# A change to a kernel

A Trainium2 kernel in raw Bass. Each change is traced through the code before it is run; then its result is given, and at the end why.

## The inputs

From the reference program:

~~~python
kernel_name = 'mk_decoder_postln_d1_seqx_r8_3126d4'
~~~

The reference program's inputs, by name, type and shape:

~~~text
x: float32 [2, 256, 512]
ctx_4096: float32 [2, 512, 512]
L0_attn_w_qkv: float32 [1536, 512]
L0_attn_q_ln_w: float32 [512]
L0_attn_q_ln_b: float32 [512]
L0_attn_k_ln_w: float32 [512]
L0_attn_k_ln_b: float32 [512]
L0_attn_w_out: float32 [512, 512]
L0_xattn_x1_scale: float32 [1]
L0_xattn_x1_zp: float32 [1]
L0_xattn_x2_scale: float32 [1]
L0_xattn_x2_zp: float32 [1]
L0_ffn_W_base: float32 [512, 512]
L0_ffn_b_base: float32 [512]
L0_ffn_W_router: float32 [8, 512]
L0_ffn_A: float32 [8, 16, 512]
L0_ffn_B: float32 [8, 512, 16]
~~~

## The kernel

This version passes the check below. Parts that the changes do not touch are left out, as marked.

~~~python
import numpy as np
import concourse.bass as bass
from concourse import mybir
from contextlib import ExitStack
P = 128
B, S, D = 2, 256, 512
TILES = B * S // P
QT = S // P
KT = D // P
H = 32
DH = D // H
PARTS = 6
PR = PARTS * DH
AUG = 32
HG = 8
NG = H // HG
VW = 32
E = 8
R = 16
ER = E * R
CTX = 512
CT = CTX // P
CLIP = 8.0
EPS = 1e-5
LORA_SCALE = 2.0
MASKED = -1e30
# ... lines 27 to 36 stand in the diff
    return [(k, k == t) for k in range(t - t % QT, t + 1)]
def build(nc, xT, xrow, wqkvT, ln, woT, ctx4, scal, wbT, arT, loraB, identf, identb, maskc, kaug, qaug, mcols, iota, out):
    fp32, bf16, u32 = mybir.dt.float32, mybir.dt.bfloat16, mybir.dt.uint32
# ... lines 40 to 42 left out
    ctx = ExitStack()
    with ctx:
        def sb(name, shape, dt=fp32):
            return ctx.enter_context(nc.sbuf_tensor(name, shape, dt))
        def pb(name, shape, dt=fp32):
            return ctx.enter_context(nc.psum_tensor(name, shape, dt))
        def sem(name):
            return ctx.enter_context(nc.semaphore(name))
# ... lines 51 to 55 left out
        ctx_s = sb("ctx_s", [P, CT, D])
        q2_s = sb("q2_s", [P, 2, CT, D], bf16)
        wb_s = sb("wb_s", [P, KT, D])
        ar_s = sb("ar_s", [P, KT, E + ER])
        lb_s = sb("lb_s", [ER, D])
        idf = sb("idf", [P, P])
# ... lines 62 to 68 stand in the diff
        inv_s = sb("inv_s", [P, 2])
        s12 = sb("s12", [P, 1])
        kaa = sb("kaa", [P, 1])
        halfs = sb("halfs", [P, 2])
        kst = sb("kst", [P, QT, H, P], bf16)
        qst = sb("qst", [P, 2, H, P], bf16)
        vaug = sb("vaug", [P, TILES, H, VW])
# ... lines 76 to 79 left out
        st6 = sb("st6", [P, 2, 6])
        mv = sb("mv", [P, 2, 2, 2])
# ... lines 82 to 115 left out
        wsel = sb("wsel", [P, 2, E])
        hw = sb("hw", [P, E, R])
        hwT = sb("hwT", [P, P])
        G = [pb(f"G{i}", [P, D]) for i in range(2)]
# ... lines 120 to 130 stand in the diff
            if st == "E":
# ... lines 132 to 151 stand in the diff
        s_full, s_free = [sem(f"s_full{i}") for i in range(2)], [sem(f"s_free{i}") for i in range(2)]
        ld_x = [sem(f"ld_x{t}") for t in range(TILES)]
        ld_w = [sem(f"ld_w{j}") for j in range(3)]
        names = ("ln id mask kaug qaug mcols xrow wo ctx scal wb ar lb iota").split()
        ld = {n: sem("ld_" + n) for n in names}
        prod = ("const_ready lin_ready v_ready st_ready mv_ready ve_ready rstd_ready n1_ready n2_ready c1_ready r_ready c2_ready "
                "c3_ready stack_ready vones qaug_ready max_ready m1 m2 m3 m4 mT_ready maug_ready exp_ready pv_done "
                "o_ready rsum_ready att_ready attT_ready r1_ready stl_ready mvl_ready vel_ready rsl_ready x1_ready "
                "qd1 qd2 qd3 q1_ready rowsum_ready arq_ready q1T_ready col_ready t1_ready r2_ready x2_ready "
                "xb_ready x2T_ready lg_ready top_ready idx_ready idxf_ready dl_ready ex_ready den_ready w_ready w0_ready w1_ready "
# ... lines 162 to 167 stand in the diff
            def load(dst, src, signal):
                sp.dma_start(dst, src).then_inc(signal, 16)
            load(xT_s[:, 0, :, :], xT[0], ld_x[0])
            load(scal_s[:, :], scal, ld["scal"])
            for j in range(3):
                load(wqkv_s[:, j, :, :], wqkvT[j], ld_w[j])
            load(ln_s[:, :, :], ln, ld["ln"])
# ... lines 175 to 181 stand in the diff
                load(mtok[:, t, :, :], mcols[t % QT], ld["mcols"])
            for t in range(2, TILES):
                load(xT_s[:, t, :, :], xT[t], ld_x[t])
            load(iota_s[:, :], iota, ld["iota"])
            load(x_s[:, :, :], xrow, ld["xrow"])
            load(wo_s[:, :, :], woT, ld["wo"])
            load(ctx_s[:, :, :], ctx4[0], ld["ctx"])
# ... lines 189 to 202 stand in the diff
                    nblk[t, g, k] = n
# ... lines 204 to 213 stand in the diff
                slot, n = use
                if n > 1:
                    pe.wait_ge(free[slot], n - 1)
                return slot
            def done(free, use):
                pe.wait_ge(free[use[0]], use[1])
            def project(bank, lhs, rhs, kts, stop=True):
# ... lines 221 to 229 stand in the diff
                    project(G[i][:, :], xT_s[:, t, :, :], wqkv_s[:, j, :, :], KT).then_inc(g_full[i], 1)
# ... lines 231 to 239 stand in the diff
                            last = nc.tensor.transpose(tb[0:PR, c * P:(c + 1) * P], stk[:, j, g * HG + c, :], idb[:, :])
                        last.then_inc(t_full[i], 1)
            def stage_c(t):
                qt = t % QT
                per = HG // (1 + qt)
# ... lines 245 to 251 stand in the diff
                for u in range(H // per):
                    i = begin(s_full, s_free, suse["C", t, u])
# ... lines 254 to 263 left out
                    last.then_inc(s_full[i], 1)
                pe.wait_ge(s["m4"], t + 1)
                i = begin(t_full, t_free, tuse["M", t])
                nc.tensor.transpose(T[i][:, :].bitcast(bf16)[:, 0:P], mtok[:, t, :, :].rearrange("p g c -> p (g c)"),
                                    idb[:, :]).then_inc(t_full[i], 1)
# ... lines 269 to 275 stand in the diff
                        i = begin(s_full, s_free, suse["E", t, g, k])
                        for bank in range(2):
# ... lines 278 to 287 left out
                        last.then_inc(s_full[i], 1)
                def values(g):
# ... lines 290 to 302 left out
                    last.then_inc(s["pv_done"] if g % 2 == 0 else t_full[i], 1)
# ... lines 304 to 308 left out
            def stage_f(t):
                for half in range(2):
                    done(t_free, tuse["E", t, half])
                    i = begin(t_full, t_free, tuse["F", t, half])
# ... lines 313 to 333 stand in the diff
                last.then_inc(g_full[i], 1)
            def stage_g(t):
                pe.wait_ge(s["q1_ready"], t + 1)
                i = begin(t_full, t_free, tuse["G", t])
# ... lines 338 to 345 stand in the diff
                i = begin(t_full, t_free, tuse["H", t])
# ... lines 347 to 356 stand in the diff
                    pe.wait_ge(ld["wb"], 16)
                    pe.wait_ge(ld["lb"], 16)
                i = begin(g_full, g_free, guse["I", t])
                project(G[i][:, :], x2T[:, t % 2, :, :], wb_s, KT, stop=False)
                pe.wait_ge(s["hw_ready"], t + 1)
                j = begin(t_full, t_free, tuse["I", t])
# ... lines 363 to 372 stand in the diff
            def full(sems, use):
                dve.wait_ge(sems[use[0]], use[1])
                return use[0]
            def tile_stats(n, src):
                nc.vector.bn_stats(stl[:, n, :], src).then_inc(s["stl_ready"], 1)
                count["stl"] += 1
                dve.wait_ge(s["stl_ready"], count["stl"])
                nc.vector.bn_aggr(mvl[:, n, :], stl[:, n, :]).then_inc(s["mvl_ready"], 1)
            def normalise(n, dst, src, signal):
                count["rsl"] += 1
                dve.wait_ge(s["rsl_ready"], count["rsl"])
                nc.vector.tensor_scalar(dst, src, mvl[:, n, 0:1], rsl[:, n, 0:1], ALU.subtract, ALU.mult).then_inc(signal, 1)
            count = {"stl": 0, "rsl": 0}
            last_read = []
# ... lines 387 to 405 stand in the diff
                    dve.wait_ge(g_free[i], guse["A", t, j][1])
                    nc.vector.bn_stats(st6[:, j, :], lin[:, j, :]).then_inc(s["st_ready"], 1)
# ... lines 408 to 420 stand in the diff
                    if t == 0:
# ... lines 422 to 439 stand in the diff
                    nc.vector.tensor_tensor(stk[:, j, :, c3at * DH:(c3at + 1) * DH], r,
                                            stk[:, j, :, c2at * DH:(c2at + 1) * DH], ALU.subtract).then_inc(s["c3_ready"], 1)
            def stage_b(t):
                if t >= 2:
                    scores_done(dve, t - 2)
                for g in range(NG):
                    i = full(t_full, tuse["B", t, 1, g])
                    nc.vector.tensor_copy(qst[0:PR, t % 2, g * HG:(g + 1) * HG, :],
                                          T[i][:, :].bitcast(bf16)[0:PR, :].rearrange("p (h q) -> p h q", q=P)).then_inc(t_free[i], 1)
            def stage_c(t):
                qt = t % QT
                per = HG // (1 + qt)
                for u in range(H // per):
                    i = full(s_full, suse["C", t, u])
                    nc.vector.tensor_reduce(mx[:, u * per:(u + 1) * per],
                                            SC[i][:, :].rearrange("p (h k) -> p h k", h=per), AX.X, ALU.max).then_inc(s_free[i], 1)
                dve.wait_ge(s_free[i], suse["C", t, u][1])
                dve.wait_ge(s_free[1 - i], suse["C", t, u - 1][1])
                if t == 0:
                    dve.wait_ge(ld["mcols"], 16 * TILES)
                m_v = mx[:, :].rearrange("p (g c) -> p g c", c=HG)
                d_v = md[:, :].rearrange("p (g c) -> p g c", c=HG)
                nc.vector.tensor_scalar(mtok[:, t, :, 0:HG], m_v, -1.0, None, ALU.mult).then_inc(s["m1"], 1)
                dve.wait_ge(s["m1"], t + 1)
                nc.vector.scalar_tensor_tensor(d_v, m_v, -1.0, mtok[:, t, :, 0:HG], ALU.mult, ALU.subtract).then_inc(s["m2"], 1)
# ... lines 465 to 469 left out
                nc.vector.tensor_copy(mT[:, :], T[i][:, :].bitcast(bf16)[:, 0:P]).then_inc(t_free[i], 1)
                dve.wait_ge(t_free[i], tuse["M", t][1])
# ... lines 472 to 475 left out
            def stage_e(t):
                for half in range(2):
                    i = full(t_full, tuse["E", t, half])
                    if t >= 1:
                        dve.wait_ge(t_full[tuse["F", t - 1, half][0]], tuse["F", t - 1, half][1])
                    nc.vector.tensor_copy(osb[:, half, :], T[i][:, :]).then_inc(t_free[i], 1)
            def stage_f(t):
                for half in range(2):
                    i = full(t_full, tuse["F", t, half])
                    o = T[i][:, :].rearrange("p (h c) -> p h c", c=VW)
# ... lines 486 to 492 stand in the diff
            def stage_o(t):
                i = full(g_full, guse["O", t])
                if t == 0:
                    dve.wait_ge(ld["xrow"], 16)
                r_free()
                nc.vector.tensor_tensor(r1[:, :], G[i][:, :], x_s[:, t, :], ALU.add).then_inc(g_free[i], 1)
                dve.wait_ge(g_free[i], guse["O", t][1])
# ... lines 500 to 502 left out
                nc.vector.tensor_scalar(qd[:, :], x1[:, t, :], inv_s[:, 0:1], scal_s[:, 1:2], ALU.mult, ALU.add).then_inc(s["qd1"], 1)
                dve.wait_ge(s["qd1"], t + 1)
                nc.vector.tensor_scalar(qd[:, :], qd[:, :], QMAX, ROUND, ALU.min, ALU.add).then_inc(s["qd2"], 1)
                dve.wait_ge(s["qd2"], t + 1)
                if t >= 1:
                    dve.wait_ge(s["rowsum_ready"], t)
                    dve.wait_ge(t_full[tuse["G", t - 1][0]], tuse["G", t - 1][1])
                nc.vector.tensor_scalar(q1b[:, :], qd[:, :], ROUND, -(ROUND + CENTRE), ALU.max, ALU.add).then_inc(s["q1_ready"], 1)
                last_read.append((s["q1_ready"], t + 1))
            def stage_s(b):
                if b == 0:
                    z = scal_s[:, :].rearrange("p (a c) -> p a c", c=2)
                    nc.vector.tensor_scalar(a12[:, :], z[:, :, 1], -1.0, CENTRE, ALU.mult, ALU.add).then_inc(s["sc1"], 1)
                    nc.vector.tensor_tensor(s12[:, :], scal_s[:, 0:1], scal_s[:, 2:3], ALU.mult).then_inc(s["sc1"], 1)
                    dve.wait_ge(s["sc1"], 2)
                    nc.vector.tensor_scalar(kaa[:, :], a12[:, 0:1], a12[:, 1:2], float(CTX), ALU.mult, ALU.mult).then_inc(s["sc2"], 1)
# ... lines 519 to 544 stand in the diff
                    dve.wait_ge(s["ex_ready"], t)
                nc.vector.tensor_tensor(dl[:, :], top[:, 1:2], top[:, 0:1], ALU.subtract).then_inc(s["dl_ready"], 1)
                nc.vector.max_index(idx[:, :], top[:, :], lg[:, sl, 0:E]).then_inc(s["idx_ready"], 1)
                dve.wait_ge(s["idx_ready"], t + 1)
                nc.vector.tensor_copy(idxf[:, :], idx[:, 0:2]).then_inc(s["idxf_ready"], 1)
                dve.wait_ge(s["ex_ready"], t + 1)
                nc.vector.tensor_scalar(den[:, :], ex[:, :], 1.0, 1.0 / LORA_SCALE, ALU.add, ALU.mult).then_inc(s["den_ready"], 1)
                dve.wait_ge(s["den_ready"], t + 1)
                nc.vector.reciprocal(w01[:, 0:1], den[:, :]).then_inc(s["w0_ready"], 1)
                dve.wait_ge(s["w0_ready"], t + 1)
                nc.vector.tensor_tensor(w01[:, 1:2], w01[:, 0:1], ex[:, :], ALU.mult).then_inc(s["w1_ready"], 1)
                dve.wait_ge(s["w1_ready"], t + 1)
                dve.wait_ge(s["idxf_ready"], t + 1)
                for j in range(2):
                    nc.vector.tensor_scalar(wsel[:, j, :], iota_s[:, :], idxf[:, j:j + 1], w01[:, j:j + 1],
                                            ALU.is_equal, ALU.mult).then_inc(s["ws0"], 1)
                dve.wait_ge(s["ws0"], 2 * t + 2)
                nc.vector.tensor_tensor(wsel[:, 0, :], wsel[:, 0, :], wsel[:, 1, :], ALU.add).then_inc(s["wsel_ready"], 1)
                dve.wait_ge(s["wsel_ready"], t + 1)
                if t >= 1:
                    dve.wait_ge(t_full[tuse["I", t - 1][0]], tuse["I", t - 1][1])
                nc.vector.tensor_tensor(hw[:, :, :], lg[:, sl, E:E + ER].rearrange("p (e r) -> p e r", r=R),
                                        wsel[:, 0, :].unsqueeze(2).broadcast_to([P, E, R]), ALU.mult).then_inc(s["hw_ready"], 1)
            def stage_i(t):
                i = full(g_full, guse["I", t])
                dve.wait_ge(s["xb_ready"], t + 1)
                r_free()
                nc.vector.tensor_tensor(r3[:, :], G[i][:, :], xb[:, t % 2, :], ALU.add).then_inc(g_free[i], 1)
                dve.wait_ge(g_free[i], guse["I", t][1])
                tile_stats(2, r3[:, :])
# ... lines 575 to 583 stand in the diff
                t, g = exp_tiles[m // NG], m % NG
                if g % 2 == 0:
                    act.wait_ge(s["pv_done"], m // 2 + 1)
                else:
                    full(t_full, tuse["E", t, g // 2])
# ... lines 589 to 596 stand in the diff
                        act.wait_ge(t_full[use[0]], use[1])
                        use = tuse["B", t - 1, j, NG - 2]
                        act.wait_ge(t_full[use[0]], use[1])
                    at = 2 if j == 0 else 0
                    nc.scalar.activation(
# ... lines 602 to 608 stand in the diff
                    nc.scalar.activation(
                        parts[:, :, at:at + step + 1:step, :],
                        res[:, j, :].rearrange("p (h d) -> p h d", d=DH).unsqueeze(2).broadcast_to([P, H, 2, DH]),
                        ACT.Copy).then_inc(s["c2_ready"], 1)
            def stage_b(t):
                if t >= QT:
                    scores_done(act, t - t % QT - 1)
                for g in range(NG):
                    i = full(t_full, tuse["B", t, 0, g])
                    nc.scalar.activation(kst[0:PR, t % QT, g * HG:(g + 1) * HG, :],
                                         T[i][:, :].bitcast(bf16)[0:PR, :].rearrange("p (h q) -> p h q", q=P),
                                         ACT.Copy).then_inc(t_free[i], 1)
            def stage_e(t):
                for g in range(NG):
                    for k in range(len(blocks_of(t))):
                        i = full(s_full, suse["E", t, g, k])
                        n = nblk[t, g, k]
# ... lines 626 to 633 stand in the diff
                nc.scalar.activation(attT[:, :, :].rearrange("p a b -> p (a b)"), T[i][:, :], ACT.Copy).then_inc(t_free[i], 1)
# ... lines 635 to 641 stand in the diff
                    act.wait_ge(s["arq_ready"], t)
                nc.scalar.activation(junk[:, :], q1b[:, :], ACT.Copy, accum_out=rsq[:, :]).then_inc(s["rowsum_ready"], 1)
# ... lines 644 to 649 stand in the diff
                nc.scalar.activation(ex[:, :], dl[:, :], ACT.Exp).then_inc(s["ex_ready"], 1)
            def stage_i(t):
                i = full(t_full, tuse["I", t])
                if t >= 1:
# ... lines 654 to 662 stand in the diff
            scale = DH ** -0.5
            def rstd(dst, tmp, var, n, ready, mid):
                nc.gpsimd.tensor_scalar(tmp, var, EPS, None, ALU.add).then_inc(s[mid], 1)
                count[mid] += 1
                pool.wait_ge(s[mid], count[mid])
# ... lines 668 to 701 stand in the diff
                    pool.wait_ge(g_free[guse["I", t - 2][0]], guse["I", t - 2][1])
                nc.gpsimd.tensor_tensor(xb[:, t % 2, :], x2[:, t, :], ln_s[:, 4, :], ALU.add).then_inc(s["xb_ready"], 1)
# ... lines 704 to 728 stand in the diff
    hi = a.astype(np.float32).astype(bfloat16)
    mid = (a - hi.astype(np.float64)).astype(np.float32).astype(bfloat16)
    lo = (a - hi.astype(np.float64) - mid.astype(np.float64)).astype(np.float32).astype(bfloat16)
    return hi, mid, lo
def constants():
# ... lines 734 to 748 left out
    qaug = np.zeros((AUG, QT, P), dtype=bfloat16)
    qaug[3 * HG:3 * HG + 3] = 1.0
    qaug[3 * HG + 3:3 * HG + 6] = pos.reshape(QT, P)[None]
# ... lines 752 to 757 stand in the diff
    from concourse.bass_utils import run_bass_kernel_spmd as _run
    f = {k: np.asarray(v) for k, v in inputs.items()}
    def rows(w, n):
        return np.ascontiguousarray(w.reshape(-1, P, n).transpose(1, 0, 2))
# ... lines 762 to 770 left out
    scal = np.concatenate([f["L0_xattn_x1_scale"], f["L0_xattn_x1_zp"], f["L0_xattn_x2_scale"], f["L0_xattn_x2_zp"]])
    scal = np.ascontiguousarray(np.broadcast_to(scal, (P, 4)))
# ... lines 773 to 775 left out
    ident, identb, masks, kaug, qaug, mcols, iota = constants()
# ... lines 777 to 787 left out
~~~

## The check

Each version is built for the chip and then run in the instruction-level simulator with its race detector on. The run must end, and the outputs must be finite and agree with the reference within bounds. A version can fail by a data race, a semaphore race, a deadlock, NaN or inf, wrong values, a read of memory that it has not written, or a refusal by the build. The simulator fills memory that was never written with NaN and refuses most reads of bytes that still belong to an earlier tile. The race detector takes semaphore waits and drains, with what follows from them, as order. Queue order serves between TensorE's matmuls and transposes, except in the row-tile case below; on another engine it does not order a compute instruction's write after an earlier compute instruction's read, whatever the distance. It also counts as data races, when nothing orders them, two engines on one PSUM bank and 32-partition quadrant, reads included; two matmuls from different row tiles of one tiling mode into one bank and quadrant; and two Pool instructions in which different Q7 cores both read or both write the same 16 partitions, the cores being counted from each operand's start partition. A wait on an engine's compute instruction covers its earlier compute instructions. Most reads of SBUF or PSUM bytes last written under another tensor's name are refused, padding included.

## Change 1, to the kernel above

~~~diff
--- before.py
+++ after.py
@@ -27,10 +27,10 @@
 QMAX = 255.0
 CENTRE = 128.0
 ROUND = 1.5 * 2.0 ** 23
-ORDER = [("A", 0), ("N", 0), ("A", 1), ("B", 0), ("N", 1), ("C", 0), ("A", 2), ("E", 0), ("B", 1), ("N", 2), ("C", 1),
-         ("F", 0), ("A", 3), ("O", 0), ("E", 1), ("B", 2), ("N", 3), ("C", 2), ("S", 0), ("G", 0), ("F", 1), ("E", 2),
-         ("B", 3), ("C", 3), ("O", 1), ("H", 0), ("G", 1), ("F", 2), ("E", 3), ("I", 0), ("O", 2), ("S", 1), ("H", 1),
-         ("G", 2), ("F", 3), ("I", 1), ("O", 3), ("H", 2), ("G", 3), ("I", 2), ("H", 3), ("I", 3)]
+ORDER = [(w[0], int(w[1]), w[2:]) for w in """
+    A0k N0k A0q N0q A0v A1kqv B0 N1kq C0 A2kqv E0 B1 N2kq C1 F0 Z0 P0 A3kqv O0 E1 B2 N3kq C2 S0 G0 F1 X0 P1 E2 B3 C3
+    O1 H0 G1 R0 F2 Z1 E3 X1 I0 P2 O2 S1 H1 R1 G2 F3 X2 I1 P3 O3 H2 R2 G3 I2 X3 H3 R3 I3
+    """.split()]
 def bank_uses(keys, slots):
     return {key: (i % slots, i // slots + 1) for i, key in enumerate(keys)}
 def blocks_of(t):
@@ -62,7 +62,6 @@
         idb = sb("idb", [P, P], bf16)
         mask_s = sb("mask_s", [P, 2, P], bf16)
         ones_b = sb("ones_b", [P, P], bf16)
-        qaug_s = sb("qaug_s", [P, QT, P], bf16)
         iota_s = sb("iota_s", [P, E])
         scal_s = sb("scal_s", [P, 4])
         a12 = sb("a12", [P, 2])
@@ -120,11 +119,11 @@
         T = [pb(f"T{i}", [P, D]) for i in range(2)]
         SC = [pb(f"SC{i}", [P, 2 * D]) for i in range(2)]
         gkeys, tkeys, skeys = [], [], []
-        for st, t in ORDER:
+        for st, t, which in ORDER:
             if st == "A":
-                gkeys += [("A", t, j) for j in range(3)]
+                gkeys += [("A", t, "kqv".index(c)) for c in which]
             if st == "B":
-                tkeys += [("B", t, j, g) for j in range(2) for g in range(NG)]
+                tkeys += [("B", t, j, g) for g in range(NG) for j in range(2)]
             if st == "C":
                 skeys += [("C", t, g) for g in range(NG * (1 + t % QT))]
                 tkeys += [("M", t)]
@@ -132,20 +131,11 @@
                 tkeys += [("E", t, 0), ("E", t, 1)]
                 skeys += [("E", t, g, k) for g in range(NG) for k in range(len(blocks_of(t)))]
             if st == "F":
-                tkeys += [("F", t, 0), ("F", t, 1), ("FT", t)]
-            if st == "O":
-                gkeys += [("O", t)]
-            if st == "S":
-                gkeys += [("S", t)]
-            if st == "G":
-                tkeys += [("G", t)]
-                gkeys += [("G", t)]
-            if st == "H":
-                tkeys += [("H", t)]
-                gkeys += [("H", t)]
-            if st == "I":
-                gkeys += [("I", t)]
-                tkeys += [("I", t)]
+                tkeys += [("F", t, 0), ("F", t, 1)]
+            if st in "PGHI":
+                tkeys += [(st, t)]
+            if st in "OSXRI":
+                gkeys += [(st, t)]
         guse, tuse, suse = bank_uses(gkeys, 2), bank_uses(tkeys, 2), bank_uses(skeys, 2)
         g_full, g_free = [sem(f"g_full{i}") for i in range(2)], [sem(f"g_free{i}") for i in range(2)]
         t_full, t_free = [sem(f"t_full{i}") for i in range(2)], [sem(f"t_free{i}") for i in range(2)]
@@ -162,6 +152,10 @@
                 "ws0 ws1 wsel_ready hw_ready hwT_ready r3_ready x3_ready out_done inv_ready q2a q2b q2_ready sc1 sc2 "
                 "qk_transposed wt_done lbias").split()
         s = {n: sem(n) for n in prod}
+        def scores_done(eng, t):
+            for g in range(NG - 2, NG):
+                for k in range(len(blocks_of(t))):
+                    eng.wait_ge(s_full[suse["E", t, g, k][0]], suse["E", t, g, k][1])
         block = ctx.enter_context(nc.Block())
         @block.sync
         def _(sp):
@@ -175,7 +169,8 @@
             load(idf[:, :], identf, ld["id"])
             load(idb[:, :], identb, ld["id"])
             load(mask_s[:, :, :], maskc, ld["mask"])
-            load(qaug_s[P - AUG:P, :, :], qaug, ld["qaug"])
+            for t in range(2):
+                load(qst[P - AUG:P, t, :, :], qaug[t % QT], s["qaug_ready"])
             load(xT_s[:, 1, :, :], xT[1], ld_x[1])
             load(kst[P - AUG:P, :, :, :], kaug, ld["kaug"])
             for t in range(TILES):
@@ -189,14 +184,17 @@
             load(ar_s[:, :, :], arT, ld["ar"])
             load(wb_s[:, :, :], wbT, ld["wb"])
             load(lb_s[:, :], loraB, ld["lb"])
-            sp.wait_ge(s["q2_ready"], CT)
+            sp.wait_ge(s["q2_ready"], 1)
             load(ctx_s[:, :, :], ctx4[1], ld["ctx"])
+            for t in range(2, TILES):
+                scores_done(sp, t - 2)
+                load(qst[P - AUG:P, t % 2, :, :], qaug[t % QT], s["qaug_ready"])
             for t in range(TILES):
                 sp.wait_ge(s["x3_ready"], t + 1)
                 sp.dma_start(out[t], x3[:, t, :]).then_inc(s["out_done"], 16)
             sp.wait_ge(s["out_done"], 16 * TILES)
         nblk, grp_of, n, m = {}, [], 0, 0
-        exp_tiles = [t for st, t in ORDER if st == "E"]
+        exp_tiles = [t for st, t, _ in ORDER if st == "E"]
         for t in exp_tiles:
             for g in range(NG):
                 for k in range(len(blocks_of(t))):
@@ -204,10 +202,6 @@
                     grp_of.append(m)
                     n += 1
                 m += 1
-        def scores_done(eng, t):
-            for g in range(NG - 2, NG):
-                for k in range(len(blocks_of(t))):
-                    eng.wait_ge(s_full[suse["E", t, g, k][0]], suse["E", t, g, k][1])
         @block.tensor
         def _(pe):
             def begin(full, free, use):
@@ -221,9 +215,9 @@
                 for kt in range(kts):
                     last = nc.tensor.matmul(bank, lhs[:, kt, :], rhs[:, kt, :], start=kt == 0, stop=stop and kt == kts - 1)
                 return last
-            def stage_a(t):
+            def stage_a(t, which):
                 pe.wait_ge(ld_x[t], 16)
-                for j in range(3):
+                for j in ["kqv".index(c) for c in which]:
                     if t == 0:
                         pe.wait_ge(ld_w[j], 16)
                     i = begin(g_full, g_free, guse["A", t, j])
@@ -231,9 +225,9 @@
             def stage_b(t):
                 if t == 0:
                     pe.wait_ge(ld["id"], 32)
-                for j in range(2):
-                    pe.wait_ge(s["c3_ready"], 2 * t + j + 1)
-                    for g in range(NG):
+                pe.wait_ge(s["c3_ready"], 2 * t + 2)
+                for g in range(NG):
+                    for j in range(2):
                         i = begin(t_full, t_free, tuse["B", t, j, g])
                         tb = T[i][:, :].bitcast(bf16)
                         for c in range(HG):
@@ -245,7 +239,7 @@
                 if t == 0:
                     pe.wait_ge(ld["mask"], 16)
                     pe.wait_ge(ld["kaug"], 16)
-                pe.wait_ge(s["qaug_ready"], t + 1)
+                pe.wait_ge(s["qaug_ready"], 16 * (t + 1))
                 for j in range(2):
                     for g in range(NG):
                         done(t_free, tuse["B", t, j, g])
@@ -269,7 +263,7 @@
             def stage_e(t):
                 pe.wait_ge(s["maug_ready"], t + 1)
                 done(g_free, guse["A", t, 2])
-                pe.wait_ge(s["const_ready"], 1)
+                pe.wait_ge(s["const_ready"], 2)
                 blks = blocks_of(t)
                 def scores(g):
                     for k, (kt, diagonal) in enumerate(blks):
@@ -313,21 +307,22 @@
                     for c in range(4):
                         last = nc.tensor.transpose(T[i][:, c * P:(c + 1) * P], osb[:, half, c * P:(c + 1) * P], idf[:, :])
                     last.then_inc(t_full[i], 1)
+            def stage_p(t):
                 for half in range(2):
                     done(t_free, tuse["F", t, half])
-                i = begin(t_full, t_free, tuse["FT", t])
+                i = begin(t_full, t_free, tuse["P", t])
                 for c in range(KT):
                     last = nc.tensor.transpose(T[i][:, c * P:(c + 1) * P], att[:, c * P:(c + 1) * P], idf[:, :])
                 last.then_inc(t_full[i], 1)
             def stage_o(t):
                 if t == 0:
                     pe.wait_ge(ld["wo"], 16)
-                done(t_free, tuse["FT", t])
+                done(t_free, tuse["P", t])
                 i = begin(g_full, g_free, guse["O", t])
                 project(G[i][:, :], attT, wo_s, KT).then_inc(g_full[i], 1)
             def stage_s(b):
-                pe.wait_ge(s["q2_ready"], CT * (b + 1))
-                pe.wait_ge(s["const_ready"], 1)
+                pe.wait_ge(s["q2_ready"], b + 1)
+                pe.wait_ge(s["const_ready"], 2)
                 i = begin(g_full, g_free, guse["S", b])
                 for kt in range(CT):
                     last = nc.tensor.matmul(G[i][:, :], ones_b[:, :], q2_s[:, b, kt, :], start=kt == 0, stop=kt == CT - 1)
@@ -338,8 +333,9 @@
                 for c in range(KT):
                     last = nc.tensor.transpose(T[i][:, :].bitcast(bf16)[:, c * P:(c + 1) * P], q1b[:, c * P:(c + 1) * P], idb[:, :])
                 last.then_inc(t_full[i], 1)
+            def stage_x(t):
                 done(t_free, tuse["G", t])
-                i = begin(g_full, g_free, guse["G", t])
+                i = begin(g_full, g_free, guse["X", t])
                 project(G[i][:, :], q1T, q2_s[:, t // QT, :, :], CT).then_inc(g_full[i], 1)
             def stage_h(t):
                 pe.wait_ge(s["x2_ready"], t + 1)
@@ -347,10 +343,11 @@
                 for c in range(KT):
                     last = nc.tensor.transpose(T[i][:, c * P:(c + 1) * P], x2[:, t, c * P:(c + 1) * P], idf[:, :])
                 last.then_inc(t_full[i], 1)
+            def stage_r(t):
                 if t == 0:
                     pe.wait_ge(ld["ar"], 16)
                 done(t_free, tuse["H", t])
-                i = begin(g_full, g_free, guse["H", t])
+                i = begin(g_full, g_free, guse["R", t])
                 project(G[i][:, 0:E + ER], x2T[:, t % 2, :, :], ar_s, KT).then_inc(g_full[i], 1)
             def stage_i(t):
                 if t == 0:
@@ -363,10 +360,13 @@
                 nc.tensor.transpose(T[j][:, 0:P], hw[:, :, :].rearrange("p e r -> p (e r)"), idf[:, :]).then_inc(t_full[j], 1)
                 done(t_free, tuse["I", t])
                 nc.tensor.matmul(G[i][:, :], hwT[:, :], lb_s[:, :], start=False, stop=True).then_inc(g_full[i], 1)
-            stages = {"A": stage_a, "B": stage_b, "C": stage_c, "E": stage_e, "F": stage_f, "O": stage_o, "S": stage_s,
-                      "G": stage_g, "H": stage_h, "I": stage_i}
-            for st, t in ORDER:
-                if st in stages:
+            stages = {"A": stage_a, "B": stage_b, "C": stage_c, "E": stage_e, "F": stage_f, "P": stage_p, "O": stage_o,
+                      "S": stage_s, "G": stage_g, "X": stage_x, "H": stage_h, "R": stage_r, "I": stage_i,
+                      "N": lambda t, which: None}
+            for st, t, which in ORDER:
+                if st in "AN":
+                    stages[st](t, which)
+                elif st in stages:
                     stages[st](t)
         @block.vector
         def _(dve):
@@ -387,19 +387,15 @@
             def r_free():
                 if last_read:
                     dve.wait_ge(*last_read[-1])
-            def stage_a(t):
-                if t == 0:
-                    dve.wait_ge(ld["scal"], 16)
-                    nc.vector.reciprocal(inv_s[:, :], scal_s[:, :].rearrange("p (a c) -> p a c", c=2)[:, :, 0]).then_inc(s["inv_ready"], 1)
-                    dve.wait_ge(s["inv_ready"], 1)
-                    nc.vector.memset(ones_b[:, :], 1.0)
-                    nc.vector.memset(halfs[:, :], -0.5)
-                    nc.vector.memset(vaug[:, :, :, DH:VW], 0.0).then_inc(s["vones"], 1)
-                    dve.wait_ge(s["vones"], 1)
-                    nc.vector.memset(vaug[:, :, :, DH:DH + 1], 1.0).then_inc(s["const_ready"], 1)
-                sl = t % 2
-                for j in range(2):
+            def stage_a(t, which):
+                if t == 0 and "k" in which:
+                    nc.vector.memset(halfs[:, :], -0.5).then_inc(s["const_ready"], 1)
+                for j in ["kqv".index(c) for c in which]:
                     i = full(g_full, guse["A", t, j])
+                    if j == 2:
+                        nc.vector.tensor_scalar(vaug[:, t, :, 0:DH], G[i][:, :].rearrange("p (h d) -> p h d", d=DH),
+                                                -CLIP, CLIP, ALU.max, ALU.min).then_inc(g_free[i], 1)
+                        continue
                     if t >= 1:
                         dve.wait_ge(s["n1_ready"], 2 * (t - 1) + j + 1)
                     nc.vector.tensor_scalar(lin[:, j, :], G[i][:, :], -CLIP, CLIP, ALU.max, ALU.min).then_inc(g_free[i], 1)
@@ -408,13 +404,18 @@
                     dve.wait_ge(s["st_ready"], 2 * t + j + 1)
                     if t >= 2:
                         dve.wait_ge(s["n2_ready"], 2 * (t - 2) + j + 1)
-                    nc.vector.bn_aggr(mv[:, sl, j, :], st6[:, j, :]).then_inc(s["mv_ready"], 1)
-                i = full(g_full, guse["A", t, 2])
-                nc.vector.tensor_scalar(vaug[:, t, :, 0:DH], G[i][:, :].rearrange("p (h d) -> p h d", d=DH),
-                                        -CLIP, CLIP, ALU.max, ALU.min).then_inc(g_free[i], 1)
-            def stage_n(t):
+                    nc.vector.bn_aggr(mv[:, t % 2, j, :], st6[:, j, :]).then_inc(s["mv_ready"], 1)
+                if t == 0 and "v" in which:
+                    dve.wait_ge(ld["scal"], 16)
+                    nc.vector.reciprocal(inv_s[:, :], scal_s[:, :].rearrange("p (a c) -> p a c", c=2)[:, :, 0]).then_inc(s["inv_ready"], 1)
+                    nc.vector.memset(ones_b[:, :], 1.0)
+                    nc.vector.memset(vaug[:, :, :, DH:VW], 0.0).then_inc(s["vones"], 1)
+                    dve.wait_ge(s["vones"], 1)
+                    nc.vector.memset(vaug[:, :, :, DH:DH + 1], 1.0).then_inc(s["const_ready"], 1)
+            def stage_n(t, which):
+                js = ["kq".index(c) for c in which]
                 sl = t % 2
-                for j in range(2):
+                for j in js:
                     if t >= 1:
                         dve.wait_ge(s["c1_ready"], 2 * (t - 1) + j + 1)
                     dve.wait_ge(s["mv_ready"], 2 * t + j + 1)
@@ -422,18 +423,18 @@
                         dve.wait_ge(s["lbias"], 1)
                     nc.vector.scalar_tensor_tensor(nrm[:, j, :], lin[:, j, :], mv[:, sl, j, 0:1], ln_s[:, 2 * j, :],
                                                    ALU.subtract, ALU.mult).then_inc(s["n1_ready"], 1)
-                for j in range(2):
+                for j in js:
                     dve.wait_ge(s["n1_ready"], 2 * t + j + 1)
                     dve.wait_ge(s["rstd_ready"], 2 * t + j + 1)
                     nc.vector.scalar_tensor_tensor(nrm[:, j, :], nrm[:, j, :], rs2[:, sl, j:j + 1], ln_s[:, 2 * j + 1, :],
                                                    ALU.mult, ALU.add).then_inc(s["n2_ready"], 1)
-                for j in range(2):
+                for j in js:
                     c1at, c2at, c3at = (2, 0, 1) if j == 0 else (0, 3, 4)
                     v = nrm[:, j, :].rearrange("p (h d) -> p h d", d=DH)
                     r = res[:, j, :].rearrange("p (h d) -> p h d", d=DH)
                     dve.wait_ge(s["c1_ready"], 2 * t + j + 1)
                     nc.vector.tensor_tensor(r, v, stk[:, j, :, c1at * DH:(c1at + 1) * DH], ALU.subtract).then_inc(s["r_ready"], 1)
-                for j in range(2):
+                for j in js:
                     c1at, c2at, c3at = (2, 0, 1) if j == 0 else (0, 3, 4)
                     r = res[:, j, :].rearrange("p (h d) -> p h d", d=DH)
                     dve.wait_ge(s["c2_ready"], 2 * t + j + 1)
@@ -486,7 +487,7 @@
                     nc.vector.reciprocal(rsum[:, half, :], o[:, :, DH]).then_inc(s["rsum_ready"], 1)
                     dve.wait_ge(s["rsum_ready"], 2 * t + half + 1)
                     if t >= 1:
-                        dve.wait_ge(t_full[tuse["FT", t - 1][0]], tuse["FT", t - 1][1])
+                        dve.wait_ge(t_full[tuse["P", t - 1][0]], tuse["P", t - 1][1])
                     nc.vector.tensor_tensor(att[:, half * 256:(half + 1) * 256].rearrange("p (h d) -> p h d", d=DH),
                                             o[:, :, 0:DH], rsum[:, half, :].unsqueeze(2).broadcast_to([P, H // 2, DH]),
                                             ALU.mult).then_inc(t_free[i], 1)
@@ -519,26 +520,32 @@
                     dve.wait_ge(s["sc2"], 1)
                 i = full(g_full, guse["S", b])
                 nc.vector.tensor_scalar(colc[:, b, :], G[i][:, :], a12[:, 0:1], kaa[:, :], ALU.mult, ALU.add).then_inc(g_free[i], 1)
-            def stage_g(t):
+            def stage_z(b):
+                dve.wait_ge(s["q2a"], b + 1)
+                nc.vector.tensor_scalar(ctx_s[:, :, :], ctx_s[:, :, :], QMAX, ROUND, ALU.min, ALU.add).then_inc(s["q2b"], 1)
+                dve.wait_ge(s["q2b"], b + 1)
+                nc.vector.tensor_scalar(q2_s[:, b, :, :], ctx_s[:, :, :], ROUND, -(ROUND + CENTRE), ALU.max,
+                                        ALU.add).then_inc(s["q2_ready"], 1)
+            def stage_x(t):
                 b = t // QT
                 dve.wait_ge(s["rowsum_ready"], t + 1)
                 nc.vector.tensor_tensor(arq[:, :], rsq[:, :], a12[:, 1:2], ALU.mult).then_inc(s["arq_ready"], 1)
                 dve.wait_ge(s["arq_ready"], t + 1)
-                i = full(g_full, guse["G", t])
+                i = full(g_full, guse["X", t])
                 dve.wait_ge(g_free[guse["S", b][0]], guse["S", b][1])
                 r_free()
                 nc.vector.scalar_tensor_tensor(r2[:, :], G[i][:, :], arq[:, :], colc[:, b, :], ALU.add, ALU.add).then_inc(g_free[i], 1)
-                dve.wait_ge(g_free[i], guse["G", t][1])
+                dve.wait_ge(g_free[i], guse["X", t][1])
                 nc.vector.scalar_tensor_tensor(r2[:, :], r2[:, :], s12[:, :], x1[:, t, :], ALU.mult, ALU.add).then_inc(s["r2_ready"], 1)
                 dve.wait_ge(s["r2_ready"], t + 1)
                 tile_stats(1, r2[:, :])
                 normalise(1, x2[:, t, :], r2[:, :], s["x2_ready"])
                 last_read.append((s["x2_ready"], t + 1))
-            def stage_h(t):
-                i = full(g_full, guse["H", t])
+            def stage_r(t):
+                i = full(g_full, guse["R", t])
                 sl = t % 2
                 nc.vector.tensor_copy(lg[:, sl, :], G[i][:, 0:E + ER]).then_inc(g_free[i], 1)
-                dve.wait_ge(g_free[i], guse["H", t][1])
+                dve.wait_ge(g_free[i], guse["R", t][1])
                 nc.vector.max(top[:, :], lg[:, sl, 0:E]).then_inc(s["top_ready"], 1)
                 dve.wait_ge(s["top_ready"], t + 1)
                 if t >= 1:
@@ -575,9 +582,12 @@
                 normalise(2, x3[:, t, :], r3[:, :], s["x3_ready"])
                 last_read.append((s["x3_ready"], t + 1))
             stages = {"A": stage_a, "N": stage_n, "B": stage_b, "C": stage_c, "E": stage_e, "F": stage_f, "O": stage_o,
-                      "S": stage_s, "G": stage_g, "H": stage_h, "I": stage_i}
-            for st, t in ORDER:
-                stages[st](t)
+                      "S": stage_s, "X": stage_x, "R": stage_r, "I": stage_i, "Z": stage_z}
+            for st, t, which in ORDER:
+                if st in "AN":
+                    stages[st](t, which)
+                elif st in stages:
+                    stages[st](t)
         @block.scalar
         def _(act):
             def values_done(m):
@@ -589,8 +599,14 @@
             def full(sems, use):
                 act.wait_ge(sems[use[0]], use[1])
                 return use[0]
-            def stage_n(t):
-                for j in range(2):
+            def stage_z(b):
+                act.wait_ge(ld["ctx"], 16 * (b + 1))
+                act.wait_ge(s["inv_ready"], 1)
+                nc.scalar.activation(ctx_s[:, :, :], ctx_s[:, :, :], ACT.Identity, bias=scal_s[:, 3:4],
+                                     scale=inv_s[:, 1:2]).then_inc(s["q2a"], 1)
+            def stage_n(t, which):
+                js = ["kq".index(c) for c in which]
+                for j in js:
                     act.wait_ge(s["n2_ready"], 2 * t + j + 1)
                     if t >= 1:
                         use = tuse["B", t - 1, j, NG - 1]
@@ -602,7 +618,7 @@
                         stk[:, j, :, at * DH:(at + 3) * DH].rearrange("p h (a d) -> p h a d", d=DH),
                         nrm[:, j, :].rearrange("p (h d) -> p h d", d=DH).unsqueeze(2).broadcast_to([P, H, 3, DH]),
                         ACT.Copy).then_inc(s["c1_ready"], 1)
-                for j in range(2):
+                for j in js:
                     act.wait_ge(s["r_ready"], 2 * t + j + 1)
                     at, step = (0, 5) if j == 0 else (3, 2)
                     parts = stk[:, j, :, :].rearrange("p h (a d) -> p h a d", d=DH)
@@ -626,8 +642,8 @@
                         if n >= PTN:
                             values_done(grp_of[n - PTN])
                         nc.scalar.activation(pt[:, n % PTN, :, :].rearrange("p h q -> p (h q)"), SC[i][:, :], ACT.Exp).then_inc(s_free[i], 1)
-            def stage_f(t):
-                i = full(t_full, tuse["FT", t])
+            def stage_p(t):
+                i = full(t_full, tuse["P", t])
                 if t >= 1:
                     use = guse["O", t - 1]
                     act.wait_ge(g_full[use[0]], use[1])
@@ -635,7 +651,7 @@
             def stage_g(t):
                 i = full(t_full, tuse["G", t])
                 if t >= 1:
-                    use = guse["G", t - 1]
+                    use = guse["X", t - 1]
                     act.wait_ge(g_full[use[0]], use[1])
                 nc.scalar.activation(q1T[:, :, :].rearrange("p a b -> p (a b)"), T[i][:, :].bitcast(bf16)[:, 0:D], ACT.Copy).then_inc(t_free[i], 1)
                 if t >= 1:
@@ -644,6 +660,7 @@
             def stage_h(t):
                 i = full(t_full, tuse["H", t])
                 nc.scalar.activation(x2T[:, t % 2, :, :].rearrange("p a b -> p (a b)"), T[i][:, :], ACT.Copy).then_inc(t_free[i], 1)
+            def stage_r(t):
                 act.wait_ge(s["dl_ready"], t + 1)
                 if t >= 1:
                     act.wait_ge(s["w1_ready"], t)
@@ -654,9 +671,12 @@
                     use = guse["I", t - 1]
                     act.wait_ge(g_full[use[0]], use[1])
                 nc.scalar.activation(hwT[:, :], T[i][:, 0:P], ACT.Copy).then_inc(t_free[i], 1)
-            stages = {"N": stage_n, "B": stage_b, "E": stage_e, "F": stage_f, "G": stage_g, "H": stage_h, "I": stage_i}
-            for st, t in ORDER:
-                if st in stages:
+            stages = {"A": lambda t, which: None, "N": stage_n, "B": stage_b, "E": stage_e, "P": stage_p, "G": stage_g,
+                      "H": stage_h, "R": stage_r, "I": stage_i, "Z": stage_z}
+            for st, t, which in ORDER:
+                if st in "AN":
+                    stages[st](t, which)
+                elif st in stages:
                     stages[st](t)
         @block.gpsimd
         def _(pool):
@@ -668,34 +688,22 @@
                 nc.gpsimd.tensor_tensor(dst, tmp, halfs[:, 0:n], ALU.pow).then_inc(s[ready], 1)
                 count[ready] += 1
             count = {"ve_ready": 0, "rstd_ready": 0, "vel_ready": 0, "rsl_ready": 0}
-            def stage_a(t):
+            def stage_a(t, which):
                 sl = t % 2
-                if t == 0:
-                    pool.wait_ge(ld["qaug"], 16)
+                if t == 0 and "k" in which:
                     pool.wait_ge(ld["ln"], 16)
                     nc.gpsimd.tensor_scalar(ln_s[:, 2:4, :], ln_s[:, 2:4, :], scale, None, ALU.mult).then_inc(s["lbias"], 1)
-                    pool.wait_ge(s["lbias"], 1)
                     pool.wait_ge(s["const_ready"], 1)
-                for j in range(2):
+                for j in ["kqv".index(c) for c in which if c != "v"]:
                     pool.wait_ge(s["mv_ready"], 2 * t + j + 1)
                     rstd(rs2[:, sl, j:j + 1], ve2[:, j:j + 1], mv[:, sl, j, 1:2], 1, "rstd_ready", "ve_ready")
-            def stage_b(t):
-                if t >= 2:
-                    scores_done(pool, t - 2)
-                for signal in ("rstd_ready", "rsl_ready", "q2_ready", "xb_ready"):
-                    if count.get(signal, 0) > 0:
-                        pool.wait_ge(s[signal], count[signal])
-                nc.gpsimd.tensor_scalar(qst[P - AUG:P, t % 2, :, :],
-                                        qaug_s[P - AUG:P, t % QT, :].unsqueeze(1).broadcast_to([AUG, H, P]),
-                                        1.0, None, ALU.mult).then_inc(s["qaug_ready"], 1)
-                pool.wait_ge(s["qaug_ready"], t + 1)
             def stage_o(t):
                 ln_rstd(0)
             def ln_rstd(n):
                 count["mvl"] = count.get("mvl", 0) + 1
                 pool.wait_ge(s["mvl_ready"], count["mvl"])
                 rstd(rsl[:, n, :], vel[:, n, :], mvl[:, n, 1:2], 1, "rsl_ready", "vel_ready")
-            def stage_g(t):
+            def stage_x(t):
                 ln_rstd(1)
                 pool.wait_ge(s["x2_ready"], t + 1)
                 if t >= 2:
@@ -704,25 +712,12 @@
                 count["xb_ready"] = t + 1
             def stage_i(t):
                 ln_rstd(2)
-            def quantise_context(c):
-                b, kt = c // CT, c % CT
-                if kt == 0:
-                    pool.wait_ge(ld["ctx"], 16 * (b + 1))
-                    pool.wait_ge(s["inv_ready"], 1)
-                v = ctx_s[:, kt, :]
-                nc.gpsimd.tensor_scalar(v, v, inv_s[:, 1:2], scal_s[:, 3:4], ALU.mult, ALU.add).then_inc(s["q2a"], 1)
-                pool.wait_ge(s["q2a"], c + 1)
-                nc.gpsimd.tensor_scalar(v, v, QMAX, ROUND, ALU.min, ALU.add).then_inc(s["q2b"], 1)
-                pool.wait_ge(s["q2b"], c + 1)
-                nc.gpsimd.tensor_scalar(q2_s[:, b, kt, :], v, ROUND, -(ROUND + CENTRE), ALU.max, ALU.add).then_inc(s["q2_ready"], 1)
-                count["q2_ready"] = c + 1
-            stages = {"A": stage_a, "B": stage_b, "O": stage_o, "G": stage_g, "I": stage_i}
-            for st, t in ORDER:
-                if st in stages:
+            stages = {"A": stage_a, "N": lambda t, which: None, "O": stage_o, "X": stage_x, "I": stage_i}
+            for st, t, which in ORDER:
+                if st in "AN":
+                    stages[st](t, which)
+                elif st in stages:
                     stages[st](t)
-                if (st, t) in (("A", 2), ("A", 3)):
-                    for c in range(CT):
-                        quantise_context((t - 2) * CT + c)
 def three_parts(a):
     bfloat16 = mybir.dt.np(mybir.dt.bfloat16)
     a = a.astype(np.float64)
@@ -752,6 +747,7 @@
     mcols = np.zeros((QT, P, H // HG, AUG), dtype=bfloat16)
     mcols[:] = np.transpose(qaug, (1, 2, 0))[:, :, None, :]
     iota = np.broadcast_to(np.arange(E, dtype=np.float32), (P, E)).copy()
+    qaug = np.ascontiguousarray(np.broadcast_to(qaug.transpose(1, 0, 2)[:, :, None, :], (QT, AUG, H, P)))
     return ident, ident.astype(bfloat16), masks, kaug, qaug, mcols, iota
 def kernel(**inputs):
     import concourse.bacc as _bacc
~~~

### Trace

1. The hunks, in diff order.
- `ORDER` becomes triples; A0/N0 split into k, q, v pieces; stages Z, P, X, R added.
- `qaug_s` is removed; the key lists are rebuilt: B interleaves j within g; F/FT, G, H split into F/P, G/X, H/R.
- `scores_done` moves up so that SP can use it.
- SP loads `qst[P - AUG:P, t, :, :]` directly, for t=0,1 early and t=2,3 late, all on `s["qaug_ready"]`.
- The second ctx load waits `q2_ready` 1.
- PE: `stage_a(t, which)`, B's loop order, `qaug_ready` at `16 * (t + 1)`, `const_ready` at 2, stages p, x, r.
- DVE: A/N take `which`; constants are split into two `const_ready` increments; new `stage_z`; waits renamed.
- ACT: new `stage_z` in place on `ctx_s`; P and R split out.
- Pool: `stage_b` and `quantise_context` are removed with their waits; the wait on `lbias` goes.
- Host: `qaug` is broadcast to (QT, AUG, H, P).

2. Split A0/N0. G uses run A0k slot 0 use 1, A0q slot 1 use 1, A0v slot 0 use 2. DVE A0k issues the `halfs` memset (`const_ready` 1), then lin, st6 and mv (`mv_ready` 1). Pool waits `const_ready` 1 and `mv_ready` 1, then raises `rstd_ready` to 1. DVE N0k waits `n1_ready` 1, `rstd_ready` 1, `c1_ready` 1 and `c2_ready` 1. ACT N0k supplies the last two with `js = [0]`. A0q/N0q carry each count to 2. Tile 1 then continues with 3 and 4. No cycle.

3. Can `const_ready` be met by the wrong increment? The second one stands in A0v, after N0k, where DVE waits on `rstd_ready`, which Pool raises after its wait on 1. PE waits for 2. The two increments are ordered. `ones_b` carries no increment, but the later memset's completion covers earlier DVE work.

4. DVE loses its wait on `inv_ready`; `stage_o` reads `inv_s`. `dve.wait_ge(s["vones"], 1)` follows the reciprocal on the same engine and a wait on a later instruction covers it. ACT's own `act.wait_ge(s["inv_ready"], 1)` orders `inv_s`, and through it `ld["scal"]`.

5. `vaug`: A0v writes columns 0:DH, the memsets write DH:VW and then DH, with `vones` between the overlapping two. PE's E waits `done(g_free, guse["A", t, 2])` and `const_ready` 2. Those bytes are written before the read.

6. B's new order. Each j now holds one T slot for all four g. DVE and ACT use `tuse["B", t, 1, g]` and `tuse["B", t, 0, g]`; PE waits for c3 at 2t+2 first. ACT N(t) waits for NG-1 and NG-2 of its j at t-1, the last reads of `stk[:, j]`. `stage_c` on PE waits for every free. The slots agree on all three engines.

7. Z. ACT waits ctx 16, scales in place and raises `q2a` to 1. DVE waits on it, rounds (`q2b` 1, waited), and writes `q2_s[:, 0]` (`q2_ready` 1). SP then reloads `ctx_s`; Z1 waits ctx 32. The second ctx DMA is issued only after the first was consumed, so `ld["ctx"]` never has two increments in flight. Scale and bias as [P, 1] operands are legal on ScalarE. One fused rounding replaces two; a rare one-step quantisation change is possible, though no sign of a failing size is visible.

8. SP deadlock? SP blocks on `q2_ready` 1, then on E0's scores, loads t=2, then on E1's scores, loads t=3. Z0 precedes C2 in every engine's list, E0 and E1 precede C2, and E1 precedes C3. No wait points forward.

9. P, X and R. `att` reuse: DVE F(t) waits `tuse["P", t - 1]`. `attT`: ACT waits `guse["O", t - 1]`. `q1T`: ACT waits `guse["X", t - 1]`. `x2T` slot 0 at H2 is rewritten after ACT's I0 waited for a transpose that PE issued after the I0 project; matmuls complete in program order. Those hold.

10. Pool's removed waits. Removed are scores_done (moved to SP), plus rstd/rsl/xb/q2 waits guarding a start partition of 96. Every remaining Pool operand printed starts at partition 0, so the cores match. Is reuse of `ve2` at tile t+1 ordered after the pow read? A(t+1)'s `mv_ready` stands behind DVE N(t), which waited `rstd_ready`. `vel` likewise stands behind `normalise`'s `rsl_ready`. Closed. DVE's `lbias` wait still guards `ln_s` rows 2 and 3.

11. Host shapes: `mcols` takes qaug before the broadcast; afterwards `qaug[t % QT]` is [32, 32, 128], the same as `qst[96:128, t, :, :]`. The same 32 partitions were previously written by Pool; DVE's `stage_b` copies touch 0:96 only. The rows are written before any read, provided the wait works.

12. Does the `qaug_ready` wait work? SP issues, with nothing between:
`for t in range(2): load(qst[P - AUG:P, t, :, :], qaug[t % QT], s["qaug_ready"])`.
Each adds 16, so the total is 32. PE at C0 executes `pe.wait_ge(s["qaug_ready"], 16 * (t + 1))`, which is 16. Two DMAs are in flight on one semaphore; the Trainium skill's page "DMA: Bandwidth & Descriptors" says completion is not FIFO per issuing engine, and that a wait for the first transfer's count can pass on the later one's increments. So, taken alone, 16 can come from the slot 1 load, or a mix, while slot 0's rows still arrive.

13. Does another wait order the t=0 load before C0? PE waits `ld_x[1]`, `ld["mask"]`, `ld["kaug"]`, the B frees, and `ld["id"]`, among others. Those are different DMAs on the same queue; the queue alone gives no completion order between DMAs. SP waits on nothing between the two loads. The waits on `ld_x[1]` and `ld["kaug"]` close it: SP issues both loads after loads 0 and 1, all on 16 DMA engines, and each engine's increment lands after its earlier writes.

14. Later trips. C1 waits 32, the full sum of both, and is sound. C2 waits 48: load t=3 is issued after `scores_done(sp, 1)`, E1, and E1 does not depend on load t=2. So loads 2 and 3 can both be in flight while PE waits 48, the same ambiguity. C3 waits 64 and is sound. By contrast, `ld_x` and `ld_w` use one semaphore per load, and `ld["id"]` and `ld["mcols"]` are waited at their full sums, 32 and 64.

15. Weighing. Order, slots, constants, Z and the Pool removals close. The open fault is `qaug_ready`: a wait of 48 that two unordered DMA increments can meet, at C2. The consequence would be a race on `qst` rows 96 to 127, but the named defect is the semaphore itself. It is independent of data. The forecast is a semaphore race report; the remaining doubt is whether the detector takes same-queue DMA increments as ordered.

Verdict before the run: it fails with a semaphore race (chance of passing: 14 in 100).

### Result

The version failed with a semaphore race.

~~~text
SemaphoreRace: PE (I-781) waits for semaphore $148 qaug_ready >= 48, which can be met by SP (I-82) (incremented it to 48) and also by SP (I-87) (incremented it to 64): on hardware the wait may pass after either.
~~~

## Trying a fix

Step 14 names it: PE (I-781) is C2's wait of 48 on qaug_ready; SP (I-82) and (I-87) are the unordered loads of tiles 2 and 3. Each slot of qst needs its own semaphore; the idle ld["qaug"] can serve slot 0.

~~~diff
--- before.py
+++ after.py
@@ -153,4 +153,5 @@
                 "qk_transposed wt_done lbias").split()
         s = {n: sem(n) for n in prod}
+        ld_qaug = [ld["qaug"], s["qaug_ready"]]
         def scores_done(eng, t):
             for g in range(NG - 2, NG):
@@ -171,5 +172,5 @@
             load(mask_s[:, :, :], maskc, ld["mask"])
             for t in range(2):
-                load(qst[P - AUG:P, t, :, :], qaug[t % QT], s["qaug_ready"])
+                load(qst[P - AUG:P, t, :, :], qaug[t % QT], ld_qaug[t])
             load(xT_s[:, 1, :, :], xT[1], ld_x[1])
             load(kst[P - AUG:P, :, :, :], kaug, ld["kaug"])
@@ -189,5 +190,5 @@
             for t in range(2, TILES):
                 scores_done(sp, t - 2)
-                load(qst[P - AUG:P, t % 2, :, :], qaug[t % QT], s["qaug_ready"])
+                load(qst[P - AUG:P, t % 2, :, :], qaug[t % QT], ld_qaug[t % 2])
             for t in range(TILES):
                 sp.wait_ge(s["x3_ready"], t + 1)
@@ -240,5 +241,5 @@
                     pe.wait_ge(ld["mask"], 16)
                     pe.wait_ge(ld["kaug"], 16)
-                pe.wait_ge(s["qaug_ready"], 16 * (t + 1))
+                pe.wait_ge(ld_qaug[t % 2], 16 * (t // 2 + 1))
                 for j in range(2):
                     for g in range(NG):
~~~

Tiles 0 and 2 now count 16 and 32 on one semaphore, tiles 1 and 3 on the other. The load of tile t is issued only after the scores of E(t-2), which follow PE's wait in C(t-2), so no two increments of one semaphore are in flight. The patch adds no semaphore and no wait on SP. The main risk is another fault that the report hid, in the reordered stages or the fused rounding of Z. Chance of passing: 84 in 100.

The patched version passed the check.

The run confirms that one semaphore per slot satisfies the check; the patched version was not run on a chip. The patch cures the fault and adds no wait. Nothing of the change is given up. It also separates loads 0 and 1 for C0, though no run tested that part alone.

## Why change 1 failed

The skill's DMA page has the rule: while two DMAs are in flight on one semaphore, a wait for less than the count that both reach proves neither complete, so such waits need one semaphore per DMA in flight. On a chip C2 could read slot 0's rows before load 2 has landed (not run); they then still hold what DVE copied from `mT` in C0. Before the change Pool raised the signal by 1 per tile and waited after each.

The trace in hindsight. The forecast of a semaphore race was right. Steps 12 and 14 decided it; step 14 holds the reported wait: "C2 waits 48: load t=3 is issued after `scores_done(sp, 1)`".

Step 15 names C2, and the report is at C2. C0 is not reported: before its wait of 16 PE has waited for `ld_x[1]` and `ld["kaug"]`, whose loads SP issues after loads 0 and 1.

The result settles the doubt in step 15: the detector did not take the increments of loads 2 and 3 as ordered, although SP issued both. Step 14 is also right that C1's wait of 32 is sound. SP issues load 2 only after its wait for `q2_ready` 1, which DVE raises in Z0, behind its own C1; that stage waits for scores which PE issues after the wait of 32. So only loads 0 and 1 can fill it. The patched version gives loads 0 and 2 one semaphore and loads 1 and 3 the other, which separates the pair that can race: 2 and 3.

To carry over. When a change moves a per-tile signal from a compute engine to several DMAs on one semaphore, check for each cumulative wait whether a load that it does not count can be issued before that wait has passed and before the loads it counts are known to have landed. If so, give the loads that can be in flight together separate semaphores, or wait for their full sum. Follow every wait that the issuing engine makes before the load, as with `q2_ready` here.
